# A change to a kernel

A Trainium2 kernel in Tile. Each change is traced through the code before it is run; then its result is given, and at the end why.

## The inputs

From the reference program:

~~~python
kernel_name = 'mk_gnn_resnorm_d1_gnn_r8_2b60a8'
~~~

The reference program's inputs, by name, type and shape:

~~~text
x: float32 [1250, 512]
src: int32 [40000]
dst: int32 [40000]
edge_attr_3: float32 [40000, 3]
edge_weight: float32 [40000]
L0_gnn_W1: float32 [128, 128]
L0_gnn_b1: float32 [128]
L0_gnn_W2: float32 [20, 384]
L0_gnn_b2: float32 [384]
L0_gnn_W3: float32 [128, 384]
L0_gnn_b3: float32 [384]
L0_gnn_U: float32 [128, 128]
L0_gnn_V: float32 [128, 128]
L0_gnn_Wu1: float32 [256, 128]
L0_gnn_bu1: float32 [128]
L0_gnn_Wu2: float32 [128, 384]
L0_gnn_bu2: float32 [384]
~~~

## The kernel

This version passes the check below. Parts that the changes do not touch are left out, as marked.

~~~python
import math
from contextlib import ExitStack
import numpy as np
import concourse.bass as bass
import concourse.tile as tile
from concourse import mybir
from concourse._compat import with_exitstack
F32 = mybir.dt.float32
F16 = mybir.dt.float16
BF16 = mybir.dt.bfloat16
F32R = mybir.dt.float32r
I32 = mybir.dt.int32
# ... lines 13 to 16 left out
P = 128
C = 128
# ... lines 19 to 27 left out
CHUNK = 512
TPC = CHUNK // P
CPG = 4
SHARE = 16
MARGIN = 8
WIN = SHARE + 2 * MARGIN
GSPAN = CPG * SHARE
REACH = GSPAN - SHARE + WIN
KEPT = P - 2 * MARGIN
LOW = 256
PARTS = 5
PACK = 4096.0
REC = 8
GROUP = 4
# ... lines 42 to 69 left out
):
    nc = tc.nc
    n_nodes, width = x.shape
    n_edges = src.shape[0]
    NB = -(-n_nodes // P)
    tail = n_nodes - (NB - 1) * P
    NCH = -(-n_edges // CHUNK)
    NGR = -(-NCH // CPG)
    NCP = NGR * CPG
    sh = Shared()
    sh.x, sh.src, sh.dst, sh.edge_attr, sh.edge_weight, sh.out = (
        x, src, dst, edge_attr, edge_weight, out,
    )
    sh.n_nodes, sh.width, sh.n_edges, sh.NB, sh.tail = n_nodes, width, n_edges, NB, tail
    sh.NCH, sh.NGR, sh.NCP = NCH, NGR, NCP
    const = ctx.enter_context(tc.tile_pool(name="const", bufs=1))
    fields = ctx.enter_context(tc.tile_pool(name="fields", bufs=1))
    sh.counts = fields.tile([P, NB, NGR * GSPAN + REACH - GSPAN], F16, name="counts")
    edges = sh.counts.rearrange("s a n -> s (a n)")[:NCP, : 10 * CHUNK].bitcast(F32)
    sh.att_r, sh.src_r, sh.wgt_r = (
        edges[:, a * CHUNK : (a + n) * CHUNK] for a, n in ((0, 3), (3, 1), (4, 1))
    )
    front_scope = ctx.enter_context(ExitStack())
    front = front_scope.enter_context(tc.tile_pool(name="front", bufs=1))
# ... lines 94 to 96 left out
    rest = n_edges - full * CHUNK
    def load_edges(t, ap, per=1):
# ... lines 99 to 101 left out
        if rest:
            nc.sync.dma_start(
                t[full : full + 1, : rest * per], flat[n:].rearrange("(o e) -> o e", o=1)
# ... lines 105 to 107 left out
    def numbers(shape, pattern, base, step, name):
        t = const.tile(shape, F32, name=name)
        nc.gpsimd.iota(
            t, pattern=pattern, base=base, channel_multiplier=step,
# ... lines 112 to 115 left out
    assert all(0 <= inside - (SHARE * c - MARGIN) < WIN for c in range(full, NCP))
# ... lines 117 to 119 left out
    sh.store = const.tile([P, NB * width * 3 // 2], F32, name="store")
    sh.xt = sh.store[:, : NB * width].rearrange("p (b f) -> p b f", f=width)
    last = n_nodes + MARGIN - (NB - 1) * P
    warm = const.tile([P, 1], F32, name="warm")
    nc.vector.memset(warm, 0.0)
    nc.vector.memset(sh.xt[last // 32 * 32 :, NB - 1, :], 0.0)
# ... lines 126 to 131 left out
    load_all_nodes(nc.scalar, slice(V, width))
    nc.scalar.activation(warm, warm, AF.Silu)
    diff = front.tile([P, P], I32)
    nc.gpsimd.iota(diff, pattern=[[1, P]], base=0, channel_multiplier=-1)
    nc.gpsimd.memset(sh.src_r[unfilled:, :], 0.0)
    nc.gpsimd.memset(sh.wgt_r[unfilled:, :], 1.0)
    part = numbers([P, 1], [[0, 1]], 0, 1, "part")
    lane = numbers([P, P], [[1, P]], 0, 0, "lane")
    half_n = numbers([P, N_RBF], [[1, N_RBF]], 1, 0, "half_n")
    load_all_nodes(nc.gpsimd, slice(0, V))
# ... lines 142 to 145 left out
    room = sh.store[:, NB * width :]
    sh.w1_sb, sh.w3_sb, sh.b3_sb = room[:C, :C], room[:C, C : C + V], room[0:1, C + V : C + 2 * V]
    sh.h_t = room[:C, C + 2 * V : C + 2 * V + NB * P]
    nc.sync.dma_start(sh.w1_sb, w1)
    sh.b1_sb = load(nc.sync, b1.rearrange("(p o) -> p o", o=1), [C, 1], "b1_sb")
    first_last = slice(0, 3, 2)
    bias_f = front.tile([BIAS_ROWS, V + 2 * C], F32, name="bias_f")
    nc.vector.memset(bias_f, 0.0)
    for row in range(0, BIAS_ROWS, 32):
        to = bias_f[row : row + 1, :]
        nc.sync.dma_start(to[:, :V], b3.rearrange("(o f) -> o f", o=1))
        nc.sync.dma_start(
            to[:, V:].rearrange("o (h c) -> o h c", c=C),
# ... lines 159 to 170 left out
    sh.w2_sb = w2_sb
    sh.u_sb = load(nc.gpsimd, u, [C, C], "u_sb")
    sh.v_sb = load(nc.gpsimd, v, [C, C], "v_sb")
    sh.wu1_sb = load(nc.gpsimd, wu1.rearrange("(h p) f -> p h f", p=C), [C, 2, C], "wu1_sb")
    sh.bu1_sb = load(nc.gpsimd, bu1.rearrange("(p o) -> p o", o=1), [C, 1], "bu1_sb")
    sh.wu2_sb = load(
        nc.gpsimd, wu2.rearrange("p (h c) -> p h c", c=C)[:, first_last, :], [C, 2, C], "wu2_sb"
    )
    sh.b3, sh.bu2 = b3, bu2
# ... lines 180 to 182 left out
    nc.vector.tensor_scalar(
        share, part[:NCP, :], float(SHARE), float(-MARGIN), op0=ALU.mult, op1=ALU.add
# ... lines 185 to 187 left out
    sh.ones_r = const.tile([BIAS_ROWS, P], BF16, name="ones_r")
    nc.vector.tensor_copy(sh.ones_r, ones[:BIAS_ROWS, :])
    nc.vector.tensor_scalar(half_n, half_n, 0.5, None, op0=ALU.mult)
    sh.ones, sh.ident, sh.lane, sh.part, sh.half_n = ones, ident, lane, part, half_n
    row_i = front.tile([P, 1], I32)
    nc.vector.tensor_copy(row_i, part)
    nc.vector.tensor_scalar(row_i, row_i, -WIN, None, op0=ALU.bitwise_and)
    place = front.tile([P, 3], F32)
    nc.vector.tensor_copy(place[:, 2:3], row_i)
    nc.vector.scalar_tensor_tensor(
        place[:, 0:1], place[:, 2:3], float(SHARE - WIN) / WIN, part, op0=ALU.mult, op1=ALU.add
# ... lines 199 to 205 left out
    sh.sel = const.tile([P, 2, P], F32, name="sel")
# ... lines 207 to 210 left out
    ends = front.tile([NCP, 2], F32)
    nc.vector.tensor_reduce(ends[:, 0:1], local_r, AX.X, ALU.min)
    nc.vector.tensor_reduce(ends[:, 1:2], local_r, AX.X, ALU.max)
    misses = front.tile([NCP, 1], F32)
    nc.vector.tensor_scalar(ends[:, 1:2], ends[:, 1:2], float(WIN - 1), None, op0=ALU.is_gt)
    nc.vector.scalar_tensor_tensor(
        misses, ends[:, 0:1], 0.0, ends[:, 1:2], op0=ALU.is_lt, op1=ALU.max
# ... lines 218 to 222 left out
    sh.local = fields.tile([P, NGR, TPC * CPG], F32, name="local")
    sh.weight = fields.tile([P, NGR, TPC * CPG], F32, name="weight")
    sh.attr = fields.tile([P, NGR, TPC * CPG, 3], F32, name="attr")
    sh.src_i = fields.tile([P, NGR, TPC * CPG], I32, name="src_i")
    sh.src_f = fields.tile([P, NGR, TPC * CPG], F32, name="src_f")
    def by_tile(ps, t, col, per, to):
# ... lines 229 to 232 left out
        nc.scalar.copy(
            to.rearrange("p g (i j) -> p i g j", i=TPC),
            tp[:, :, :NCP].rearrange("p i (g j) -> p i g j", j=CPG),
        )
    s_ts = []
    def turn_s(b0, n):
# ... lines 239 to 243 left out
        s_ts.append(s_t)
# ... lines 245 to 250 left out
    sh.by_tile = by_tile
# ... lines 252 to 257 left out
    for s_t, span in zip(s_ts[1:], spans[1:]):
        inner_layer(s_t, *span)
    sh.bias = const.tile([BIAS_ROWS, V + 2 * C], BF16, name="bias")
# ... lines 261 to 264 left out
    low_row = slice(BIAS_ROWS - 1, BIAS_ROWS)
    nc.vector.tensor_sub(sh.bias[low_row, :], bias_f[low_row, :], sh.bias[low_row, :])
    sh.table1 = tc.dram_tile([NB * P, V + 2 * C], F32, name="table1")
    sh.table2 = tc.dram_tile([NB * P, width], F32, name="table2")
# ... lines 269 to 277 left out
def by_sixteen(n):
    whole = n // 16 * 16
    return [(first, end) for first, end in ((0, whole), (whole, n)) if end > first]
def load_nodes(engine, sh, to, first, end, cols, at=0):
    low, high, node = places(sh, first)
    if end > first + 1:
        n = P * (end - first)
        engine.dma_start(
            to[:, first - at : end - at, cols],
# ... lines 287 to 289 left out
    for i, j in by_sixteen(high - low):
        engine.dma_start(to[low + i : low + j, first - at, cols], sh.x[node + i : node + j, cols])
# ... lines 292 to 321 left out
def second_table(tc, sh):
    nc = tc.nc
    NB, width, x1, ident = sh.NB, sh.width, sh.x1, sh.ident
    with tc.tile_pool(name="upd1", bufs=1) as one, tc.tile_pool(
        name="upd2", bufs=1
    ) as two, tc.tile_pool(name="ps_upd", bufs=1, space=PSUM) as ps_upd:
# ... lines 328 to 331 left out
        for b in range(NB):
# ... lines 333 to 350 left out
            for i in range(3):
                nc.tensor.matmul(vv_p[:, i, :], vu_t[:, i, :], sh.v_sb, start=True, stop=True)
# ... lines 353 to 360 left out
        for b in range(NB):
# ... lines 362 to 377 left out
            row = two.tile([P, width], F32)
# ... lines 379 to 406 left out
def first_table(tc, sh):
    nc = tc.nc
    NB = sh.NB
    with tc.tile_pool(name="node1", bufs=1) as one, tc.tile_pool(
        name="node2", bufs=2
    ) as two, tc.tile_pool(name="ps_node", bufs=2, space=PSUM) as ps_node:
        s_t = one.tile([C, NB * P], F32)
        h_t = one.tile([C, NB * P], F32)
        for b0 in range(0, NB, 4):
            n = min(4, NB - b0)
            cols = slice(b0 * P, (b0 + n) * P)
# ... lines 418 to 437 left out
def windowed(tc, sh):
    nc = tc.nc
    NB, NGR, NCH, width = sh.NB, sh.NGR, sh.NCH, sh.width
    lane, ident = sh.lane, sh.ident
    last_rows = sh.n_edges - (NCH - 1) * CHUNK
    NP = NB * P
    BANK = 512
    EPG = TPC * CPG
    ROWS = 4
    assert NP == PARTS * LOW and P == 2 * GSPAN and WIN == 2 * SHARE and NGR == 2 * NB
    assert LOW == 2 * P and PARTS * REACH <= BANK and sh.n_nodes + MARGIN <= NP
    def lanes(g, i, j):
        c = g * CPG + j
        if c >= NCH:
            return 0
        n = CHUNK if c < NCH - 1 else last_rows
        return max(0, min(P, n - i * P))
    batches = [(g, i) for g in range(NGR) for i in range(TPC) if lanes(g, i, 0)]
    NT = len(batches)
    def tiles(g, i):
        return [j for j in range(CPG) if lanes(g, i, j)]
    def runs(g, i):
        out = []
        for j in tiles(g, i):
            if out and lanes(g, i, out[-1][-1]) == lanes(g, i, j):
                out[-1].append(j)
            else:
                out.append([j])
        return [(slice(js[0], js[-1] + 1), len(js), lanes(g, i, js[0])) for js in out]
    def group_rows(g):
        return max(j + 1 for j in range(CPG) if lanes(g, 0, j)) * WIN
    def last_tile(g, j):
        return max(i for i in range(TPC) if lanes(g, i, j))
    resid = tc.dram_tile([NP, width], F32, name="resid")
    spilled = tc.dram_tile([NP, width], F32, name="spilled")
    counts = sh.counts
    by_group = counts.rearrange("s (p h) n -> s h p n", h=2)
    def table2(b, k):
        if k < 2:
            return sh.xt[:, b, k * width // 2 : (k + 1) * width // 2].bitcast(BF16)
        at = NB * width + b * width // 2
        return sh.store[:, at : at + width // 2].bitcast(BF16)
    with tc.tile_pool(name="msg", bufs=4) as pool, tc.tile_pool(
        name="rbf", bufs=1
    ) as rbf, tc.manual_schedule(), ExitStack() as banks:
        number = pool.tile([P, LOW], F16, name="number", bufs=1)
        nc.gpsimd.iota(
            number, pattern=[[1, LOW]], base=0, channel_multiplier=0,
            allow_small_or_imprecise_dtypes=True,
        )
        turn = pool.tile([P, 2, N_RBF, EPG], F32, name="turn", bufs=1)
        NE = NGR * EPG
        every = sh.weight.rearrange("p g t -> p (g t)")
        inv = pool.tile([P, V], F32, name="vv", bufs=1)[:, :NE]
        ratio = pool.tile([P, NE], F32, name="ratio", bufs=1)
# ... lines 493 to 500 left out
        part = pool.tile([P, V], F32, name="square", bufs=1)[:, :NE]
# ... lines 502 to 507 left out
        def fades(part):
            if part == 0:
# ... lines 510 to 514 left out
        def floors(to, size):
            nc.vector.tensor_scalar(
                to, src_f, 1.0 / size, -0.5 + 0.5 / size, op0=ALU.mult, op1=ALU.add
            )
            nc.vector.tensor_scalar(to, to, MAGIC, MAGIC, op0=ALU.add, op1=ALU.subtract)
        def split_sources(step):
            if step == 0:
                floors(part, LOW)
                nc.vector.scalar_tensor_tensor(
                    column, part[:, :, None].to_broadcast([P, NE, 2]), float(WIN),
# ... lines 525 to 532 left out
            nc.vector.scalar_tensor_tensor(
                worth, part, -2.0, worth, op0=ALU.mult, op1=ALU.add
# ... lines 535 to 539 left out
        sums = {1: pool.tile([P, width], F32, name="sums_1", bufs=2)}
        nc.gpsimd.memset(sums[1][P - WIN :, :], 0.0)
        def work():
            return ps_work.tile([P, BANK], F32, name="work")
        rows_of, msgs, onehots, turned, hots, spread = {}, {}, {}, {}, {}, {}
        aggs, adjs, ebs, pairs = {}, {}, {}, {}
        sync = mybir.DependencyInfo(mybir.DependencyClass.Sync, mybir.DependencyReason.DATA)
        def gather(t, behind=None):
            g, i = batches[t]
            rows_t = pool.tile([P, CPG, V + 2 * C], F32, name="rows_t", bufs=ROWS)
            for j in tiles(g, i):
                n = lanes(g, i, j)
                got = nc.gpsimd.indirect_dma_start(
# ... lines 553 to 555 left out
                    in_offset=bass.IndirectOffsetOnAxis(
                        ap=sh.src_i[:n, g, i * CPG + j : i * CPG + j + 1], axis=0
                    ),
                )
                if behind is not None and j == 0:
                    tc.add_manual_dep(
                        got.ins, behind.ins.name, sync,
                        reason="so that rows come while PE is ahead of DVE",
                    )
            rows_of[t] = rows_t
        def make_turns(g, n, part):
            shape = [P, n, N_RBF, EPG]
            args = turn[:, :n].rearrange("p g n t -> p (g n t)")
            if part == 0:
                share = ratio[:, g * EPG : (g + n) * EPG].rearrange("p (g t) -> p g t", t=EPG)
# ... lines 571 to 574 left out
            elif part == 1:
                wholes[g] = rbf.tile([P, 2 * N_RBF * EPG], F32, name="whole")[:, : n * N_RBF * EPG]
# ... lines 577 to 579 left out
            elif part == 2:
                nc.vector.tensor_sub(args, args, wholes.pop(g))
            elif part == 3:
                nc.scalar.activation(args, args, AF.Sin, scale=TWO_PI)
        wholes = {}
        basis = pool.tile([P, EPG, FEAT], F32, name="basis", bufs=1)
        nc.gpsimd.memset(basis[:, :, N_RBF:], 0.0)
        nc.gpsimd.memset(basis[:, :, N_RBF], 1.0)
        def make_basis(g):
            nc.vector.tensor_mul(
                basis[:, :, :N_RBF],
                turn[:, (g + 1) % 2 if g else 0].rearrange("p n t -> p t n"),
                fade[:, g * EPG : (g + 1) * EPG, None].to_broadcast([P, EPG, N_RBF]),
            )
        def turn_basis(g):
            tp = work()
            for i in range(TPC):
                nc.tensor.transpose(
                    tp[:, i * P : (i + 1) * P],
                    basis[:, i * CPG : (i + 1) * CPG, :].rearrange("p t f -> p (t f)"), ident,
                )
            turned[g] = pool.tile([P, TPC, P], F32, name="basis_t", bufs=2)
            nc.scalar.copy(turned[g].rearrange("p i e -> p (i e)"), tp)
        def make_hot(g):
            hot = pool.tile([P, EPG, WIN], F32, name="hot", bufs=2)
            nc.vector.tensor_tensor(
                hot,
                lane[:, None, :WIN].to_broadcast([P, EPG, WIN]),
                sh.local[:, g, :, None].to_broadcast([P, EPG, WIN]),
                op=ALU.is_equal,
            )
# ... lines 611 to 617 stand in the diff
                spread[g][:, at],
                hots[g][:, at, None, :].to_broadcast([P, n, 3, WIN]),
                sh.attr[:, g, at, :, None].to_broadcast([P, n, 3, WIN]),
            )
        def distances(t):
            g, i = batches[t]
            onehots[t] = pool.tile([P, CPG, P], F16, name="one", bufs=3)
            for j in tiles(g, i):
                e = g * EPG + i * CPG + j
                nc.scalar.activation(
                    onehots[t][:, j, :], number[:, :P], AF.Abs, bias=low[:, e : e + 1]
                )
        def mark_sources(t):
            g, i = batches[t]
            for j in tiles(g, i):
                e = g * EPG + i * CPG + j
                one = onehots[t][:, j, :]
                nc.scalar.activation(
                    one, one, AF.Relu, scale=less[:, e : e + 1], bias=worth[:, e : e + 1]
                )
        def edge_factors(t):
            g, i = batches[t]
            eb = ps_work.tile([P, CPG, BANK], F32, name="eb")
            for j in tiles(g, i):
                rows = slice(j * FEAT, j * FEAT + N_RBF + 1)
                made = nc.tensor.matmul(
                    eb[:, j, :V], turned[g][rows, i, :], sh.w2_sb[rows, :],
                    start=True, stop=True,
                )
            ebs[t] = eb
            return made
        def messages(t):
            g, i = batches[t]
            eb, rows_t = ebs.pop(t), rows_of.pop(t)
            msg = pool.tile([P, CPG, V + 2 * C], F32, name="msg", bufs=2)
            for js, n, m in runs(g, i):
                nc.vector.tensor_mul(msg[:m, js, V:], rows_t[:m, js, V:], eb[:m, js, C:V])
                nc.vector.tensor_mul(
                    msg[:m, js, :V].rearrange("p t (k c) -> p t k c", k=3),
                    rows_t[:m, js, :V].rearrange("p t (k c) -> p t k c", k=3),
                    eb[:m, js, None, :C].to_broadcast([m, n, 3, C]),
                )
            msgs[t] = msg
        def make_pair(t):
            g, i = batches[t]
            pair = pool.tile([P, CPG, PARTS * WIN], F16, name="pair", bufs=2)
            for js, n, m in runs(g, i):
                e = g * EPG + i * CPG + js.start
                shape = [m, n, PARTS * WIN // 2, 2]
                nc.vector.tensor_tensor(
                    pair[:m, js, :].rearrange("p t (l h) -> p t l h", h=2),
                    number[:m, : PARTS * WIN].rearrange("p (l h) -> p l h", h=2)[
                        :, None
                    ].to_broadcast(shape),
                    column[:m, e : e + n, None, :].to_broadcast(shape),
                    op=ALU.is_equal,
                )
            pairs[t] = pair
        def add_messages(t):
            g, i = batches[t]
            if i == 0:
                aggs[g] = ps_sum.tile([P, width], F32, name="agg")
            agg, msg, js = aggs[g], msgs.pop(t), tiles(g, i)
            for j in js:
                m = lanes(g, i, j)
                nc.tensor.matmul(
                    agg[j * WIN : (j + 1) * WIN, :], hots[g][:m, i * CPG + j, :],
                    msg[:m, j, :width], start=(i == 0), stop=False, skip_group_check=True,
                )
            for c in range(3):
                for j in js:
                    m = lanes(g, i, j)
                    nc.tensor.matmul(
                        agg[j * WIN : (j + 1) * WIN, c * C : (c + 1) * C],
                        spread[g][:m, i * CPG + j, c, :], msg[:m, j, width:],
                        start=False, stop=(i == last_tile(g, j) and c == 2),
                        skip_group_check=True,
                    )
        def count_links(t):
            g, i = batches[t]
            if i == 0:
                adjs[g] = ps_sum.tile([P, BANK], F32, name="adj")
            adj, one, pair, js = adjs[g], onehots.pop(t), pairs.pop(t), tiles(g, i)
            to = adj[:, : PARTS * REACH].rearrange("s (p n) -> s p n", n=REACH)
            for j in js:
                m = lanes(g, i, j)
                at = j * SHARE
                nc.tensor.matmul(
                    to[:, :, at : at + WIN], one[:m, j, :],
                    pair[:m, j, :].rearrange("e (p n) -> e p n", n=WIN),
                    start=(i == 0 and j == js[0]), stop=(i == last_tile(g, j)),
                    skip_group_check=True,
                )
        def close_group(g):
            agg, rows = aggs.pop(g), group_rows(g)
            if g % 2 == 0:
                assert rows == P
                sums[g] = pool.tile([P, width], F32, name="sums_0", bufs=1)
                nc.scalar.copy(sums[g], agg)
            else:
                if rows < KEPT:
                    assert rows == P - WIN
# ... lines 720 to 728 left out
            if g % 2 and g + 2 < NGR:
                assert rows == P
                sums[g + 2] = pool.tile([P, width], F32, name="sums_1", bufs=2)
                nc.scalar.copy(sums[g + 2][P - WIN :, :], agg[P - WIN :, :])
# ... lines 733 to 738 left out
        def keep_counts(g):
            both = boths.pop(g)
# ... lines 741 to 744 left out
            if g:
                to = by_group[:, :, :, g * GSPAN : (g + 1) * GSPAN - (2 * GSPAN - REACH)]
                nc.vector.tensor_add(to, to, both[:, :, :, : REACH - GSPAN])
        boths = {}
        def reach(g):
            return tiles(g, 0)[-1] * SHARE + WIN
# ... lines 751 to 754 left out
        def sum_block(b, k):
            if k == 0:
                blks[b] = work()
            nc.tensor.matmul(
                blks[b], sh.sel[:, k, :], sums.pop(2 * b + k), start=(k == 0), stop=(k == 1)
            )
        def take_block(b):
            blk, xb = blks.pop(b), sh.xt[:, b, :]
            x1 = pool.tile([P, width], F32, name="x1", bufs=2)
# ... lines 764 to 770 left out
        def keep_rest(b):
            both = pool.tile([P, width], F32, name="both_x", bufs=1)
# ... lines 773 to 784 left out
        def times_u(b):
# ... lines 786 to 793 left out
            upd[b].append(vu)
# ... lines 795 to 811 left out
        def lengths(b):
            square = upd[b].pop()
            tp = work()
            over_parts(tp[:, :P], square, True)
            upd[b].append(tp)
        def root(b):
            tp = upd[b].pop()
            n_t = pool.tile([C, P], F32, name="n_t", bufs=1)
            nc.scalar.activation(n_t, tp[:, :P], AF.Sqrt)
            upd[b].append(n_t)
# ... lines 822 to 836 left out
        def factors(b):
# ... lines 838 to 842 left out
            upd[b].append(s1)
# ... lines 844 to 854 left out
        def end_row(b):
            h_t, prod = upd.pop(b)
            sp = work()
            layer(sp[:, :C], h_t, 1, False)
            over_parts(sp[:, :C], prod, False)
            nc.scalar.copy(x1s[b][:, V:], sp[:, :C])
        def part_row(b, k):
            if k < 2:
                nc.scalar.copy(table2(b, k), x1s[b])
            else:
                nc.vector.tensor_sub(table2(b, 2), x1s.pop(b), table2(b, 1))
        def less_part(b):
            nc.vector.tensor_sub(x1s[b], x1s[b], table2(b, 0))
        accs, rest, held = {}, {}, {}
        ACCS = 1 + 2 + CPG
        def accumulator(b):
            if b == ACCS + 1:
                return work()
            if b in (0, ACCS):
                return ps_sum.tile([P, width], F32, name="agg")
            if b in (1, ACCS + 2):
                return ps_sum.tile([P, BANK], F32, name="adj")
            if b == 2:
                return ps_sum.tile([P, BANK], F32, name="begun")
            if b == 3:
                held["eb"] = ps_work.tile([P, CPG, BANK], F32, name="eb")
            return held["eb"][:, b - 3, :]
        def five_rows(name, bufs):
            to = pool.tile([P, CPG, V + 2 * C], F32, name=name, bufs=bufs)
            return to.rearrange("p h f -> p (h f)").rearrange("p (n f) -> p n f", f=width)
        def rows_from(ap, first, n):
            return ap[first * P : (first + n) * P, :].rearrange("(n p) f -> p n f", p=P)
        def load_begun(first):
            n = min(5, len(begun) - first)
            to = five_rows("rows_t", ROWS)
            nc.sync.dma_start(to[:, :n, :], rows_from(spilled, first, n))
            for k in range(n):
                partial[first + k] = to[:, k, :]
        def load_rest(first):
            n = min(5, NB - first)
            to = five_rows("msg", 2)
            nc.sync.dma_start(to[:, :n, :], rows_from(resid, first, n))
            for k in range(n):
                b = first + k
                rest[b] = to[:, k, :]
                if b in partial:
                    nc.gpsimd.tensor_add(rest[b], rest[b], partial.pop(b))
        def products(acc, b, first, end, start, stop):
            for a in range(first, end):
                for k in range(3):
                    nc.tensor.matmul(
                        acc, counts[:, a, b * P : (b + 1) * P], table2(a, k),
                        start=(start and a == first and k == 0),
                        stop=(stop and a == end - 1 and k == 2),
                    )
        begun, partial = {}, {}
        def begin_out(b, a, last):
            if a == 0:
                accs[b] = ps_sum.tile([P, BANK], F32, name="begun")
            products(accs[b], b, a, a + 1, a == 0, last)
            if last:
                to = pool.tile([P, width], F32, name="begun", bufs=2)
                nc.scalar.copy(to, accs.pop(b))
                nc.sync.dma_start(spilled[b * P : (b + 1) * P, :], to)
        def add_out(b, first, end):
            new = b not in accs
            if new:
                accs[b] = accumulator(b)
            products(accs[b], b, first, end, new, end == NB)
        ending = {}
        def end_out(b):
            row = rest.pop(b)
            nc.vector.tensor_add(row, row, accs.pop(b))
            stats = pool.tile([P, 6], F32, name="stats")
            nc.vector.bn_stats(stats, row)
            moments = pool.tile([P, 2], F32, name="moments")
            nc.vector.bn_aggr(moments, stats)
            scale = pool.tile([P, 2], F32, name="scale")
            nc.scalar.activation(scale[:, 0:1], moments[:, 1:2], AF.Sqrt, bias=eps)
            nc.scalar.activation(scale[:, 1:2], moments[:, 0:1], AF.Identity, scale=-1.0)
            ending[b] = row, scale
        def norm_out(b):
            row, scale = ending.pop(b)
            nc.vector.reciprocal(scale[:, 0:1], scale[:, 0:1])
            nc.scalar.activation(scale[:, 1:2], scale[:, 1:2], AF.Identity, scale=scale[:, 0:1])
            nc.scalar.activation(row, row, AF.Identity, scale=scale[:, 0:1], bias=scale[:, 1:2])
            low, high, node = places(sh, b)
            for i, j in by_sixteen(high - low):
                nc.sync.dma_start(sh.out[node + i : node + j, :], row[low + i : low + j, :])
        last_step = {}
        for t, (g, _) in enumerate(batches):
            last_step[g] = t
        first, early, late, dve = {}, {}, {}, {}
        def at(when, step, rank, fn, *args):
            when.setdefault(step, []).append((rank, fn, args))
        for g in range(NGR):
            end = last_step[g] + 1
            at(early, end, 0, close_group, g)
            at(dve, end, 5, low_counts, g)
            at(dve, end + (2 if g % 2 else 3), 3, keep_counts, g)
        for t in range(NT):
            if t + 1 < NT:
                at(first, t, 9, distances, t + 1)
                at(early, t, 5, mark_sources, t + 1)
        for g in range(1, NGR, 2):
            base, n = 4 * g - 4, min(2, NGR - g)
            at(dve, max(0, base - 3), 4, make_turns, g, n, 0)
            at(dve, max(0, base - 1), 6, make_turns, g, n, 1)
            at(dve, base + 1, 6, make_turns, g, n, 2)
            at(dve, base + 1, 6, make_turns, g, n, 3)
            at(dve, base + 2, 4, make_hot, g)
            at(dve, base + 2, 5, make_basis, g)
            at(first, base + 3, 1, turn_basis, g)
            at(dve, base + 3, 2, make_spread, g, 0)
            at(dve, base + 4, 2, make_spread, g, 1)
            if n > 1:
                at(dve, base + 3, 4, make_basis, g + 1)
                at(early, base + 5, 1, turn_basis, g + 1)
                at(dve, base + 5, 3, make_hot, g + 1)
                at(dve, base + 6, 2, make_spread, g + 1, 0)
                at(dve, base + 7, 2, make_spread, g + 1, 1)
        begins, ends = [], {}
        for b in range(NB):
            begin = last_step[2 * b + 1] + 1
            begins.append(begin)
            if b < NB - 1:
                assert begin == 8 * b + 8
                at(late, begin, 1, sum_block, b, 0)
                at(first, begin + 1, 1, sum_block, b, 1)
                links_at = (
                    (dve, 1, 1, take_block), (dve, 4, 3, keep_rest), (early, 3, 6, turn_nodes),
                    (early, 4, 1, times_u), (late, 4, 1, times_uv), (late, 5, 1, lengths),
                    (first, 6, 3, root), (late, 6, 1, hidden), (first, 7, 1, curve),
                    (late, 7, 1, factors), (dve, 8, 1, scale_row),
                )
                last = (early, 10, 6)
            else:
                for k in range(2):
                    at(late, begin, 1, sum_block, b, k)
                links_at = (
                    (dve, 0, 3, take_block), (dve, 1, 2, keep_rest), (early, 1, 6, turn_nodes),
                    (early, 2, 1, times_u), (late, 2, 1, times_uv), (late, 3, 1, lengths),
                    (first, 4, 3, root), (early, 4, 1, hidden), (first, 5, 1, curve),
                    (early, 5, 1, factors), (dve, 6, 1, scale_row),
                )
                last = (first, 7, 1)
            for when, step, rank, fn in links_at:
                at(when, begin + step, rank, fn, b)
            when, step, rank = last
            if begin + step < NT:
                ends[b] = end = begin + step
                at(when, end, rank, end_row, b)
                parts = (first, end + 1, 2), (dve, end + 3, 2), (first, end + 4, 2), (dve, end + 4, 3)
            else:
                ends[b] = end = begin + min(step, 9)
                at(first, end, 1, end_row, b)
                parts = ((dve, end, 9),) * 4
            for (when, step, rank), fn, *args in zip(
                parts, (part_row, less_part, part_row, part_row), (b,) * 4, (0, None, 1, 2)
            ):
                at(when, step, rank, fn, *(a for a in args if a is not None))
        slots = ((7, late), (6, early), (0, early), (1, late), (3, late), (5, late), (2, late), (4, late))
        for c, of in zip(range(4, NB), ((0,), (1, 2), (3, 4), (5,), (6,), (7,))):
            units = []
            for k, b in enumerate(of):
                n = begun[b] = c - 1 if k == len(of) - 1 else c - 2
                units += [(b, a, a == n - 1) for a in range(n)]
            of_steps = sorted(
                (slots[k % len(slots)] for k in range(len(units))), key=lambda slot: slot[0]
            )
            for (b, a, ends_b), (step, when) in zip(units, of_steps):
                at(when, begins[c - 1] + step, 8, begin_out, b, a, ends_b)
        free = last_step[NGR - 1] + 2
        for first_b in range(0, NB, 5):
            at(dve, NT, 8, load_begun, first_b)
            at(dve, free + 1, 8, load_rest, first_b)
        old = NB - 1
        units = [(b, a) for a in range(old) for b in range(ACCS) if a >= begun.get(b, 0)]
        spare = [(when, step) for step in range(free, ends[NB - 1] + 1) for when in (first, early, late)]
        for n, (b, a) in enumerate(units):
            when, step = spare[n * len(spare) // len(units)]
            at(when, step, 7, add_out, b, a, a + 1)
        def run(when, step):
            for _, fn, args in sorted(when.get(step, []), key=lambda task: task[0]):
                fn(*args)
        att_r, src_r, wgt_r = sh.att_r, sh.src_r, sh.wgt_r
        def turn_weights():
            sh.by_tile(ps_rows, wgt_r, 0, 1, sh.weight)
        def number_sources():
            nc.vector.tensor_scalar(src_r, src_r.bitcast(I32), float(MARGIN), None, op0=ALU.add)
        def turn_sources():
            sh.by_tile(ps_rows, src_r, 0, 1, sh.src_f)
            nc.vector.tensor_copy(sh.src_i, sh.src_f)
        def turn_attr(k):
            sh.by_tile(ps_rows, att_r, k, 3, sh.attr[:, :, :, k])
        uv_sb = pool.tile([C, C], F32, name="uv", bufs=1)
        with tc.tile_pool(name="ps_rows", bufs=1, space=PSUM) as ps_rows:
            beside = {0: number_sources, 2: turn_sources}
            for b in range(NB):
                if b % 4 == 0:
                    name, bufs = (("rows_t", ROWS), ("msg", 2), ("msg", 2))[b // 4]
                    row = pool.tile([P, CPG, V + 2 * C], F32, name=name, bufs=bufs)
# ... lines 1057 to 1061 left out
                table_row(nc, sh, pp, b, row[:, b % 4, :])
                if b in beside:
                    beside[b]()
            turn_weights()
            ratios()
            cosines()
            for k in range(3):
                make_turns(0, 1, k)
                turn_attr(k)
            make_turns(0, 1, 3)
            fades(0)
            fades(1)
            make_basis(0)
            make_hot(0)
            split_sources(0)
            split_sources(1)
            ut_p = ps_rows.tile([C, C], F32, name="ut")
            nc.tensor.transpose(ut_p, sh.u_sb, ident)
# ... lines 1080 to 1086 stand in the diff
        turn_basis(0)
        distances(0)
        mark_sources(0)
        ahead = 3
        for t in range(min(ahead, NT)):
            gather(t)
        edge_factors(0)
        for t in range(max(*first, *early, *late, *dve) + 1):
            if t < NT:
                messages(t)
            if t < NT:
                make_pair(t)
            if t == 0:
                make_spread(0, 0)
                make_spread(0, 1)
            run(first, t)
            if 1 <= t <= NT:
                add_messages(t - 1)
                count_links(t - 1)
            run(early, t)
            if t + 1 < NT:
                made = edge_factors(t + 1)
            if t + ahead < NT:
                gather(t + ahead, made)
            run(late, t)
            run(dve, t)
        for b in range(ACCS):
            add_out(b, old, NB)
        assert NB == ACCS + 3
        add_out(ACCS + 1, begun.get(ACCS + 1, 0), NB)
        end_out(0)
        add_out(ACCS, begun.get(ACCS, 0), NB)
        end_out(1)
        add_out(ACCS + 2, begun.get(ACCS + 2, 0), NB)
        order = (*range(ACCS), ACCS + 1, ACCS, ACCS + 2)
        for k in range(2, NB):
            norm_out(order[k - 2])
            end_out(order[k])
        norm_out(order[-2])
        norm_out(order[-1])
def general(tc, sh):
    with ExitStack() as ctx:
        _general(ctx, tc, sh)
def _general(ctx, tc, sh):
    nc = tc.nc
    n_edges, width, NB = sh.n_edges, sh.width, sh.NB
    lane, ident = sh.lane, sh.ident
    nc.vector.memset(sh.xt[:, NB - 1, :], 0.0)
    nc.scalar.dma_start(
        sh.xt[:, : NB - 1, :], sh.x[: (NB - 1) * P, :].rearrange("(b p) f -> p b f", p=P)
    )
    nc.scalar.dma_start(sh.xt[: sh.tail, NB - 1, :], sh.x[(NB - 1) * P :, :])
    nc.sync.dma_start(sh.b3_sb, sh.b3.rearrange("(o f) -> o f", o=1))
    first_table(tc, sh)
    EP = max(p for p in range(1, P + 1) if n_edges % p == 0)
    EJ = n_edges // EP
    NG = n_edges // (GROUP * P) + NB
    NT = NG * GROUP
    edges = ctx.enter_context(tc.tile_pool(name="edges", bufs=1))
    sh.bu2_sb = edges.tile([P, 2, C], F32, name="bu2_sb")
    for h, first in ((0, 0), (1, 2 * C)):
# ... lines 1148 to 1150 left out
    xt = edges.tile([P, NB, width], F32)
# ... lines 1152 to 1157 left out
    sort_pool = sort_scope.enter_context(tc.tile_pool(name="sort", bufs=1))
# ... lines 1159 to 1164 left out
    assert EJ <= sh.NGR * TPC * CPG
    weight_e = sh.weight.rearrange("p g t -> p (g t)")[:EP, :EJ]
    nc.sync.dma_start(weight_e, sh.edge_weight.rearrange("(p j) -> p j", p=EP))
    before = edges.tile([P, P], F32)
    diff = sort_pool.tile([P, P], I32)
    nc.gpsimd.iota(diff, pattern=[[1, P]], base=0, channel_multiplier=-1)
    nc.vector.tensor_scalar(before, diff, 0.0, None, op0=ALU.is_gt)
# ... lines 1172 to 1174 left out
    nc.gpsimd.iota(
        group_no, pattern=[[1, NG]], base=0, channel_multiplier=0,
        allow_small_or_imprecise_dtypes=True,
    )
    zeros = edges.tile([P, width], F32)
    nc.vector.memset(zeros, 0.0)
    records = tc.dram_tile([P * NT, REC], F32, name="records")
    sums1 = tc.dram_tile([NG * P, width], F32, name="sums1")
    sums2 = tc.dram_tile([NG * P, width], F32, name="sums2")
    slots = edges.tile([P, NT, REC], F32)
    nc.gpsimd.memset(slots, 0.0)
    nc.gpsimd.memset(slots[:, :, 3], 1.0)
    nc.gpsimd.memset(slots[:, :, 4], -1.0)
    nc.sync.dma_start(records.rearrange("(p t) f -> p t f", t=NT), slots)
# ... lines 1189 to 1208 left out
    end = edges.tile([P, NB], F32)
    first = sort_pool.tile([EP, NB], F32)
    with tc.tile_pool(name="ps_sort", bufs=1, space=PSUM) as ps_sort:
# ... lines 1212 to 1222 left out
        nc.vector.tensor_tensor_scan(end, ones[:, :NB], groups, 0.0, op0=ALU.mult, op1=ALU.add)
        nc.vector.tensor_sub(start, end, groups)
# ... lines 1225 to 1233 left out
    slot = sort_pool.tile([EP, EJ], F32)
    nc.vector.tensor_reduce(slot, upto.rearrange("p b j -> p j b"), AX.X, ALU.add)
    slot_i = sort_pool.tile([EP, EJ], I32)
    nc.vector.tensor_copy(slot_i, slot)
# ... lines 1238 to 1242 left out
    nc.vector.scalar_tensor_tensor(row_i, lane_i, float(NT), tile_i, op0=ALU.mult, op1=ALU.add)
    scatters = []
    for j in range(EJ):
# ... lines 1246 to 1251 left out
        tc.declare_no_dep(st.ins, group="scatters", reason="each edge has a slot of its own")
        tc.add_to_no_dep_group("scatters", st.ins)
        scatters.append(st)
# ... lines 1255 to 1261 left out
    nc.vector.tensor_scalar(last_f, end, -1.0, float(P), op0=ALU.add, op1=ALU.mult)
    last_i = edges.tile([P, NB], I32)
    nc.vector.tensor_scalar(last_i, last_f, sh.part, None, op0=ALU.add)
    sort_scope.close()
    got = nc.sync.dma_start(slots, records.rearrange("(p t) f -> p t f", t=NT))
# ... lines 1267 to 1269 left out
    src_i = edges.tile([P, NT], I32)
    nc.vector.tensor_copy(src_i, slots[:, :, 5])
    basis = edges.tile([P, NT, FEAT], F32)
# ... lines 1273 to 1275 left out
    TQ = NT // NQ
    with tc.tile_pool(name="rbf", bufs=2) as rbf:
        for q in range(NQ):
            ts = slice(q * TQ, (q + 1) * TQ)
            wave = waves(nc, rbf, turns(nc, rbf, slots[:, ts, 3], sh.half_n, TQ), TQ)
            damp(nc, rbf, slots[:, ts, 3], wave, basis[:, ts, :], TQ)
    def edge_sums(table, sums, begin, finish, add, pool, ps_agg):
# ... lines 1283 to 1285 left out
        def close_group(g):
            total_g = pool.tile([P, width], F32, name="total_g", bufs=4)
            nc.vector.scalar_tensor_tensor(
                total_g, running[0], keep[:, g : g + 1], aggs.pop(g), op0=ALU.mult, op1=ALU.add
# ... lines 1290 to 1292 left out
        for step in range(NT + LAG):
            t = step
            if t < NT:
# ... lines 1296 to 1302 left out
                begin(t, rows_t)
                hots[t] = pool.tile([P, P], F32, name="hot", bufs=4)
                nc.vector.tensor_scalar(hots[t], lane, slots[:, t, 4:5], None, op0=ALU.is_equal)
            t = step - LAG
            if t >= 0:
                g, i = divmod(t, GROUP)
                if i == 0:
                    aggs[g] = ps_agg.tile([P, width], F32, name="agg")
                nc.tensor.matmul(
                    aggs[g], hots.pop(t), finish(t), start=(i == 0), stop=(i == GROUP - 1)
# ... lines 1313 to 1316 left out
        for b in range(NB):
            block = pool.tile([P, width], F32, name="block", bufs=4)
# ... lines 1319 to 1325 left out
    with tc.tile_pool(name="msg", bufs=4) as pool, tc.tile_pool(
# ... lines 1327 to 1329 left out
    ) as ps_bt, tc.manual_schedule():
# ... lines 1331 to 1338 left out
        def edge_factors(t):
# ... lines 1340 to 1342 left out
            ebs[t] = ps_eb.tile([P, V], F32, name="eb")
            rows = slice(i * FEAT, i * FEAT + N_RBF + 1)
# ... lines 1345 to 1347 left out
        def begin1(t, rows_t):
            if t + LEAD < NT:
                edge_factors(t + LEAD)
            eb = ebs.pop(t)
            msg = pool.tile([P, V + 2 * C], F32, name="msg")
            nc.vector.tensor_mul(msg[:, V:], rows_t[:, V:], eb[:, C:])
            along = pool.tile([P, V], F32, name="along")
            for k in range(3):
                nc.scalar.activation(
                    along[:, k * C : (k + 1) * C], msg[:, V + C :], AF.Copy,
                    scale=slots[:, t, k : k + 1],
                )
            nc.vector.tensor_mul(
                by_component(msg[:, :V]),
                by_component(rows_t[:, :V]),
                eb[:, None, :C].to_broadcast([P, 3, C]),
            )
            msgs[t] = msg, along
        def finish1(t):
            msg, along = msgs.pop(t)
            nc.vector.tensor_add(msg[:, :V], msg[:, :V], along)
            return msg[:, : V + C]
# ... lines 1370 to 1383 left out
    ) as ps_agg:
        nc.vector.tensor_add(xt, xt, x1)
        def add2(b, block):
            nc.vector.tensor_add(x1[:, b, :], xt[:, b, :], block)
            n = P if b < NB - 1 else sh.tail
            y = pool.tile([P, width], F32, name="y")
            normalize(tc, sh, pool, x1[:, b, :], y, 0, n, b * P)
        rows_of = {}
        with tc.manual_schedule():
            edge_sums(sh.table2, sums2, rows_of.__setitem__, rows_of.pop, add2, pool, ps_agg)
# ... lines 1394 to 1399 left out
def kernel(**inputs):
# ... lines 1401 to 1404 left out
    for name in _INS:
        a = np.ascontiguousarray(inputs[name])
        arrays[f"in_{name}_dram"] = a
        args.append(
# ... lines 1409 to 1412 left out
    for i, (shape, dtype) in enumerate(_OUTS):
        args.append(
# ... lines 1415 to 1422 left out
~~~

## The check

Each version is built for the chip and then run in the instruction-level simulator with its race detector on. The run must end, and the outputs must be finite and agree with the reference within bounds. A version can fail by a data race, a semaphore race, a deadlock, NaN or inf, wrong values, a read of memory that it has not written, or a refusal by the build. The simulator fills memory that was never written with NaN and refuses most reads of bytes that still belong to an earlier tile. Tile gives a tile its slot at its first write; tiles of one tag take their slots in the order in which the code first writes them, while other ready work may be reordered; a deadlock over slots is found when the kernel is built.

## Change 1, to the kernel above

~~~diff
--- before.py
+++ after.py
@@ -611,7 +611,7 @@
             hots[g] = hot
         def make_spread(g, half):
             if half == 0:
-                spread[g] = pool.tile([P, EPG, 3, WIN], F32, name="spread", bufs=2)
+                spread[g] = pool.tile([P, EPG, 3, WIN], F32, name="spread", bufs=1)
             n = EPG // 2
             at = slice(half * n, (half + 1) * n)
             nc.vector.tensor_mul(
@@ -1080,7 +1080,11 @@
             ut = pool.tile([C, P], F32, name="n_t", bufs=1)
             nc.scalar.copy(ut, ut_p)
             uv_p = ps_rows.tile([C, C], F32, name="uv_p")
-            nc.tensor.matmul(uv_p, ut, sh.v_sb, start=True, stop=True)
+            r1 = pool.tile([C, C], mybir.dt.float32r, name="r1", bufs=1)
+            nc.vector.tensor_copy(r1, sh.v_sb)
+            r2 = pool.tile([C, C], mybir.dt.float32r, name="r2", bufs=1)
+            nc.vector.tensor_copy(r2, ut[:, :C])
+            nc.tensor.matmul(uv_p, r2, r1, start=True, stop=True)
             nc.scalar.copy(uv_sb, uv_p)
         ps_work = banks.enter_context(tc.tile_pool(name="ps_work", bufs=1, space=PSUM))
         ps_sum = banks.enter_context(tc.tile_pool(name="ps_sum", bufs=1, space=PSUM))
~~~

### Trace

1. Hunk 1: tag "spread" in `pool` goes from `bufs=2` to `bufs=1`. The tile is [P, EPG, 3, WIN] F32 with EPG = 4*4 = 16 and WIN = 32, so 16*3*32*4 = 6144 bytes per partition per slot. Hunk 2: the `uv_p` matmul takes `r2`, `r1` in place of `ut`, `sh.v_sb`; two new float32r tiles [C, C], 512 bytes per partition each, are filled by VectorE copies. PSUM tile `uv_p` keeps its name and shape.

2. Space. Hunk 1 frees 6144 bytes and hunk 2 adds 1024, a net fall of 5120 bytes. No sum is needed.

3. Hunk 2, operands. `r1` is written whole by `tensor_copy(r1, sh.v_sb)`; `sh.v_sb` was loaded in the setup as [C, C]. `r2` is written from `ut[:, :C]`; `ut` is [C, P] with C = P = 128, filled by `nc.scalar.copy(ut, ut_p)` from the transpose of `sh.u_sb`. The matmul computes lhsT.T @ rhs, so `r2` as the first operand and `r1` as the second give u @ v as before. Both operands share one dtype, all reads are SBUF, and the output is fp32 in one bank with `start=True`.

4. Hunk 2, order. VectorE writes both tiles, PE reads them, and ScalarE evacuates `uv_p`; these are tracked tile accesses with derived semaphores. Tags "r1" and "r2" have one tile each, so no slot is reused. VectorE waits here for ScalarE's `ut`, which waits for PE's transpose, which needs nothing that VectorE issues later. No cycle. Is the float32r rounding too coarse? The Trainium skill does not give its accuracy; the product is one 128-term matmul of weights, so a large error is unlikely, though the bound is not printed.

5. Hunk 1, lifetimes. The first write of `spread[g]` is the `tensor_mul` in `make_spread(g, 0)`. Its last read is the PE matmul `spread[g][:m, i * CPG + j, c, :]` in `add_messages(t)` for the group's last batch. Batches of group g are t = 4g..4g+3 for full groups, and `add_messages(t - 1)` runs in step t, so the last read of group g is issued in step 4g+4. With one slot, `spread[g+1]` may be written only after that read.

6. First trip. `make_spread(0, 0)` is issued in step 0. For g = 1, base = 0: `at(dve, base + 3, 2, make_spread, g, 0)` puts `spread[1]` at the end of step 3. The last read of `spread[0]` is `add_messages(3)` in step 4. Does that read need VectorE work behind the blocked write? It needs `msgs[3]`, made by `messages(3)` at the top of step 3, ahead of it. PE's preceding `edge_factors(4)` needs `eb` freed by `messages(3)` and `turned[1]`, whose basis was made in dve step 2. `count_links(2)` uses `make_pair(2)`. So, with each engine on its own queue, this handover only stalls.

7. Second trip. Still g = 1 with n = 2: `at(dve, base + 6, 2, make_spread, g + 1, 0)` puts `spread[2]` at the end of step 6. The last read of `spread[1]` is `add_messages(7)` in step 8. It reads `msgs[7]`, written by `messages(7)`, VectorE instructions at the top of step 7, behind the `spread[2]` write on VectorE. Thus VectorE's write of `spread[2]` waits for PE's `add_messages(7)`, which waits for VectorE's `messages(7)`, which is queued behind that write. This is a cycle.

8. Can reordering break it? The code stands inside `tc.manual_schedule()`, whose name and the hand-laid step lists indicate that issue order on each engine is the written one. The Trainium skill states VectorE's queue is strict FIFO, so once queued nothing passes the blocked write. With the former two slots `spread[2]` took the slot of `spread[0]`, last read in step 4, two steps earlier, so no wait pointed forward.

9. Middle and end. For g = 9, base = 32: `spread[10]` is issued in step 38, and `spread[9]` is last read in step 40, needing `messages(39)`. Same cycle. For g = 19, base = 72, and `min(2, NGR - g)` = 1 with NGR = 20; only `spread[19]` is issued, in step 75, against the read of `spread[18]` in step 76, needing `messages(75)`, already issued. The odd handovers stall only; each even one closes a cycle.

10. Weighing. The float32r hunk is complete and legal on the printed lines, with only a small rounding doubt. The single "spread" slot gives a certain circular wait from group 2 onwards when issue order is kept, and slot deadlocks are found at the build, before any values exist. The forecast is a deadlock; what remains for a pass is a scheduler that moves `messages(7)` ahead of the blocked write.

Verdict before the run: it deadlocks (chance of passing: 5 in 100).

### Result

The version deadlocked.

~~~text
DeadlockException: Deadlock detected!
Tile spread_857 (needed by I-858, InstTensorTensor from kernel.py::617) is waiting for a slot of tag 'spread' (without tag= or offset=, a tile's tag is its name) of pool 'msg' (bufs=1); all of that tag's slots are held by spread_678.
Tile eb_893 (needed by I-894, InstMatmult from kernel.py::643) is waiting for a slot of tag 'eb' (without tag= or offset=, a tile's tag is its name) of pool 'ps_work' (bufs=1); all of that tag's slots are held by eb_839.
If the tiles on a line above must be live at the same time, raise bufs= for their tag or give some of them another tag.
  line 1423, in kernel: with tile.TileContext(nc) as tc:
~~~

## Trying a fix

Steps 5 to 7 already found this fault: `spread_857`, the tile of group 2, waits for `spread_678` in the one slot of `bufs=1`, while `eb_893` waits behind `eb_839`. A repair has to issue each group's writes after the previous group's last read; moving the four step entries keeps the single slot.

~~~diff
--- before.py
+++ after.py
@@ -966,5 +966,5 @@
             at(dve, base + 2, 5, make_basis, g)
             at(first, base + 3, 1, turn_basis, g)
-            at(dve, base + 3, 2, make_spread, g, 0)
+            at(dve, base + 4, 2, make_spread, g, 0)
             at(dve, base + 4, 2, make_spread, g, 1)
             if n > 1:
@@ -972,6 +972,6 @@
                 at(early, base + 5, 1, turn_basis, g + 1)
                 at(dve, base + 5, 3, make_hot, g + 1)
-                at(dve, base + 6, 2, make_spread, g + 1, 0)
-                at(dve, base + 7, 2, make_spread, g + 1, 1)
+                at(dve, base + 8, 2, make_spread, g + 1, 0)
+                at(dve, base + 8, 2, make_spread, g + 1, 1)
         begins, ends = [], {}
         for b in range(NB):
~~~

For odd g, `spread[g]` is now written late in step `base + 4`, after the previous group's last `add_messages` and before its own first read in step `base + 5`. `spread[g + 1]` is written in step `base + 8`, between the reads of steps `base + 8` and `base + 9`. Every slot wait points backward, and both tags keep their space. Equal ranks keep half 0 first. What remains is the accuracy or legality of the float32r product, which the deadlock hid. Chance of passing: 87 in 100.

The patched version passed the check.

The run confirms that the single "spread" slot suffices and that the float32r lines pass; no chip ran it. The patch cures the fault and gives up part of the lead of the spread writes over their reads. "moving the four step entries" is false: three move, and half 1 of odd `g` was already at `base + 4`. "has to issue each group's writes after" overstates: step 6's odd handover only stalls, so moving it was likely unneeded, though untested. An even group's writes could likely also stand in the `dve` list of step `base + 7`, since `messages(base + 7)` is issued at the top of that step; this is untested too.

## Why change 1 failed

The deciding rule is the slot wait combined with the written order under `tc.manual_schedule()` and VectorE's strict FIFO queue: a write may wait for a read only if that read needs nothing queued behind the write on the same engine. Two slots protected these lines before the change: `spread[2]` then took the slot of `spread[0]`, last read in step 4, before the write in step 6.

On a chip. The build stops while the instructions are being ordered, so no program exists and nothing reaches a chip.

The trace in hindsight. The forecast was right. Step 7 decided it, by finding `messages(7)` queued between the write in step 6 and the read in step 8. Step 6 holds for the first handover, and the `eb` line of the message agrees. Step 8 rested partly on a guess from the name `manual_schedule`, which the build result bears out. The float32r doubt of step 4 is settled for this check: the patched version keeps those lines and passes.

To carry over. When a tag in a hand-ordered schedule loses a slot, compare the step of each tile's first write with the last read of the tile it now displaces, and check whether that read needs later work on the writer's engine; test both handovers of a two-group pattern.
